# A change to a kernel

A Trainium2 kernel in Tile. Each change is traced through the code before it is run; then its result is given, and at the end why.

## The inputs

The reference program's inputs, by name, type and shape:

~~~text
x: float32 [8, 256, 512]
ctx_2048: float32 [8, 256, 512]
L0_xattn_Wq: float32 [512, 512]
L0_xattn_Wk: float32 [128, 512]
L0_xattn_Wv: float32 [128, 512]
L0_xattn_Wfc: float32 [512, 512]
L0_xattn_bfc: float32 [512]
L0_ffn_gate_w: float32 [32, 512]
L0_ffn_Wg: float32 [32, 512, 192]
L0_ffn_Wu: float32 [32, 512, 192]
L0_ffn_Wd: float32 [32, 192, 512]
L0_ffn_cWg: float32 [16, 512, 128]
L0_ffn_cWu: float32 [16, 512, 128]
L0_ffn_cWd: float32 [16, 128, 512]
~~~

## The kernel

This version passes the check below. Parts that the changes do not touch are left out, as marked.

~~~python
from functools import partial
from contextlib import ExitStack, nullcontext
import concourse.bass as bass
import concourse.tile as tile
from concourse import mybir
from concourse.ap import dram_disjoint_views
from concourse.masks import make_identity
from concourse._compat import with_exitstack
F32 = mybir.dt.float32
I32 = mybir.dt.int32
U32 = mybir.dt.uint32
AF = mybir.ActivationFunctionType
ALU = mybir.AluOpType
AX = mybir.AxisListType
P = 128
B, S, E = 8, 256, 512
HEADS, GROUPS, HD = 32, 8, 16
NT = B * S // P
KC = E // P
NE, NCH, TOPK = 32, 16, 4
SMALL_SCALE = 0.05
LN_EPS = 1e-5
AHEAD, AHEAD_OF = 2, B - 2
CAPS = [352] + [320] * 3 + [304] * 4 + [288] * 4 + [272] * 5 + [256] * 2 + [240] * 6
CAPS += [224] * 3 + [208, 192, 160, 128]
RANKS = [len(CAPS) - 1, len(CAPS) - 2] + list(range(len(CAPS) - 2))
SHARES = [CAPS[r] for r in RANKS]
NS = (max(CAPS) + P - 1) // P
HALF, QUARTER = P // 2, P // 4
DRAINS = (7, 15, 23)
WARM = 24
MAXT = B * S
NO_ONE = NS * P
class InOrder:
    def __init__(self, tc, engine):
        self.tc, self.engine, self.last = tc, engine, None
    def __getattr__(self, name):
        instruction = getattr(self.engine, name)
        def issue(*args, **kwargs):
            this = instruction(*args, **kwargs)
            if self.last is not None:
                self.tc.add_manual_dep(
                    this.ins, self.last.ins.name,
                    mybir.DependencyInfo(mybir.DependencyClass.NoSync, mybir.DependencyReason.SCHED_ONLY),
                    reason="its slot comes later",
                )
            self.last = this
            return this
        return issue
@with_exitstack
def xattn_moe(ctx: ExitStack, tc, x, ctxT, wqT, wkT, wvT, wfcT, bfc, gateT, wx, ws, out):
    nc = tc.nc
    pe, dve, act = (InOrder(tc, e) for e in (nc.tensor, nc.vector, nc.scalar))
    const = ctx.enter_context(tc.tile_pool(name="const", bufs=1))
    small = ctx.enter_context(tc.tile_pool(name="small", bufs=4))
    xn_all = nc.dram_tensor("xn_all", (B * S + NO_ONE, E), F32, kind="Internal").ap()
    lists = nc.dram_tensor("lists", (NE * MAXT, 2), F32, kind="Internal").ap()
    tbl_i = nc.dram_tensor("tbl_i", (P, 2), I32, kind="Internal").ap()
    tbl_f = nc.dram_tensor("tbl_f", (P, 1), F32, kind="Internal").ap()
    list_views = dram_disjoint_views(lists, NT * TOPK)
    ident = const.tile([P, P], F32, tag="ident", name="ident")
    make_identity(nc, ident)
    ones = const.tile([P, P], F32, tag="ones", name="ones")
    dve.memset(ones, 1.0)
    taken = const.tile([P, NE], F32, tag="taken", name="taken")
    dve.memset(taken, 0.0)
    block = const.tile([P, 2], F32, tag="block", name="block")
    free = const.tile([P, 2], F32, tag="free", name="free")
    ident_b = ident.rearrange("p (i r d) -> p i r d", r=2, d=HD)
    for r in range(2):
        dve.tensor_reduce(block[:, r : r + 1], ident_b[:, :, r, :], AX.XY, ALU.add)
        dve.tensor_reduce(free[:, r : r + 1], ident_b[:, :, 1 - r, 0], AX.X, ALU.add)
    mhalf = const.tile([P, 1], F32, tag="mhalf", name="mhalf")
    nc.gpsimd.memset(mhalf, -0.5)
    gate_sb = const.tile([P, KC, NE], F32, tag="gate", name="gate_sb")
    fills = []
    def counting(name, n, step, per_partition, base=0):
        i = const.tile([P, n], I32, tag=f"{name}_i", name=f"{name}_i")
        nc.gpsimd.iota(i, [[step, n]], base=base, channel_multiplier=per_partition)
        f = const.tile([P, n], F32, tag=f"{name}_f", name=f"{name}_f")
        fills.append(lambda: dve.tensor_copy(f, i))
        return i, f
    token_i = const.tile([P, NT], I32, tag="token", name="token_i")
    nc.gpsimd.iota(token_i, [[P, NT]], base=NO_ONE, channel_multiplier=1)
    _, part_f = counting("part", 1, 0, 1)
    _, col_f = counting("col", P, 1, 0)
    iota_e = col_f[:, :NE]
    _, base_f = counting("base", NE, MAXT, 0)
    _, edge_f = counting("edge", MAXT // P, P, 0)
    earlier = const.tile([P, P], F32, tag="earlier", name="earlier")
    fills.append(lambda: dve.tensor_scalar(earlier, col_f, part_f, None, ALU.is_gt))
    nothing = const.tile([P, E], F32, tag="nothing", name="nothing")
    ys = ctx.enter_context(tc.tile_pool(name="ys", bufs=1))
    ls = ctx.enter_context(tc.tile_pool(name="ls", bufs=6))
    no_one = const.tile([NE, NO_ONE, 2], F32, tag="no_one", name="no_one")
    caps = const.tile([P, NE], F32, tag="caps", name="caps")
    units = [
        [const.tile([P, NS * P], F32, tag=f"{n}{i}", name=f"{n}{i}") for n in "atb"]
        for i in range(2)
    ]
    def fill():
        for f in fills:
            f()
        for i in range(NE):
            if i == 0 or CAPS[i] != CAPS[i - 1]:
                nc.gpsimd.memset(caps[:, i:], float(CAPS[i]))
        for u in units[0] + units[1]:
            nc.gpsimd.memset(u, 0.0)
    def fill_blanks():
        dve.memset(nothing, 0.0)
        dve.memset(no_one, 0.0)
        nc.gpsimd.iota(
            no_one[:, :, 0].bitcast(I32), [[1, NO_ONE]], base=0, channel_multiplier=0
        )
    with ExitStack() as att:
        a6 = att.enter_context(tc.tile_pool(name="a6", bufs=6))
        aq = att.enter_context(tc.tile_pool(name="aq", bufs=3))
        a2 = att.enter_context(tc.tile_pool(name="a2", bufs=2))
        a1 = att.enter_context(tc.tile_pool(name="a1", bufs=1))
        a3 = att.enter_context(tc.tile_pool(name="a3", bufs=3))
        aw = att.enter_context(tc.tile_pool(name="aw", bufs=1))
        bw = att.enter_context(tc.tile_pool(name="bw", bufs=1))
        b3 = att.enter_context(tc.tile_pool(name="b3", bufs=3))
        b2 = att.enter_context(tc.tile_pool(name="b2", bufs=2))
        ax = att.enter_context(tc.tile_pool(name="ax", bufs=8))
        ps_s = att.enter_context(tc.tile_pool(name="ps_s", bufs=1, space=bass.MemoryType.PSUM))
        ps_t = att.enter_context(tc.tile_pool(name="ps_t", bufs=1, space=bass.MemoryType.PSUM))
        ps_m = att.enter_context(tc.tile_pool(name="ps_m", bufs=4, space=bass.MemoryType.PSUM))
        acc = {}
        def statistics(src, n):
            st = small.tile([P, 6], F32, tag="st", name=f"st{n}")
            latest["seen"] = dve.bn_stats(st, src)
            mv = small.tile([P, 2], F32, tag="mv", name=f"mv{n}")
            dve.bn_aggr(mv, st)
            ve = small.tile([P, 1], F32, tag="ve", name=f"ve{n}")
            dve.tensor_scalar(ve, mv[:, 1:2], LN_EPS, None, ALU.add)
            rstd = small.tile([P, 1], F32, tag="rstd", name=f"rstd{n}")
            latest["rstd"] = nc.gpsimd.tensor_tensor(rstd, ve, mhalf, ALU.pow)
            return mv, rstd
        def scaled(dst, src, of):
            mv, rstd = of
            latest["scaled"] = dve.tensor_scalar(
                dst, src, mv[:, 0:1], rstd, ALU.subtract, ALU.mult
            )
        later = []
        def hold(load):
            if passed:
                tc.add_manual_dep(
                    load.ins, passed[-1].ins.name,
                    mybir.DependencyInfo(mybir.DependencyClass.Sync, mybir.DependencyReason.DATA),
                    reason="earlier loads go first",
                )
        passed, latest = [], {}
        def load_x(b):
            for t in (2 * b, 2 * b + 1):
                acc[t] = ax.tile([P, E], F32, tag="acc", name=f"acc{t}")
                hold(nc.sync.dma_start(out=acc[t], in_=x[t * P : (t + 1) * P, :]))
        def load_ctx(b, queue=nc.sync):
            t = b3.tile([P, KC, S], F32, tag="ctx", name=f"ctx_{b}")
            latest["load"] = queue.dma_start(
                out=t, in_=ctxT[b].rearrange("p (kc n) -> p kc n", kc=KC)
            )
            return t
        wq_sb = bw.tile([P, KC, E], F32, tag="wq", name="wq_sb")
        wk_sb = bw.tile([P, KC, P], F32, tag="wk", name="wk_sb")
        wv_sb = bw.tile([P, KC, P], F32, tag="wv", name="wv_sb")
        wfc_sb = aw.tile([P, KC, E], F32, tag="wfc", name="wfc_sb")
        bfc_sb = aw.tile([P, E], F32, tag="bfc", name="bfc_sb")
        for t, queue in ((0, nc.sync), (1, nc.scalar)):
            acc[t] = ax.tile([P, E], F32, tag="acc", name=f"acc{t}")
# ... lines 171 to 174 left out
        with tc.issue_after(latest["load"].ins):
            act.activation(small.tile([P, 1], F32, tag="warm", name="warm"), ones[:, :1], AF.Exp)
        pm = ps_m.tile([P, KC, P], F32, tag="pm", name="pm_warm")
        for i in range(WARM):
            pe.transpose(pm[:, i % KC, :], ident, ident)
        mixers = [aw.tile([P, 2, GROUPS, 32], F32, tag=f"va{i}", name=f"va{i}") for i in range(3)]
        def clear_values():
            clear = nc.gpsimd.memset(mixers[0], 0.0)
            tc.add_manual_dep(
# ... lines 184 to 209 left out
        def norm(t):
            xns[t] = b2.tile([P, E], F32, tag=f"xn{t % 2}", name=f"xn_{t}")
            of = statistics(acc[t], f"a{t}")
            def scale():
                scaled(xns[t], acc[t], of)
                nc.gpsimd.tensor_tensor(acc[t], acc[t], bfc_sb, ALU.add)
            later.append(scale)
        def project(b):
            xT = b2.tile([P, KC, S], F32, tag="xT", name=f"xT_{b}")
            qT = [aq.tile([P, KC, S], F32, tag=f"qT{r}", name=f"qT_{b}_{r}") for r in range(2)]
            kT = a2.tile([P, 2, S], F32, tag="kT", name=f"kT_{b}")
            k1 = b3.tile([P, 2, S], F32, tag="k1", name=f"k1_{b}")
# ... lines 222 to 224 left out
            def turn_x(i):
                t = 2 * b + i
                pm = ps_m.tile([P, KC, P], F32, tag="pm", name=f"pmx_{t}")
                for c in range(KC):
                    pe.transpose(pm[:, c, :], xns[t][:, c * P : (c + 1) * P], ident)
                (dve.tensor_copy if t == 1 else act.copy)(xT[:, :, i * P : (i + 1) * P], pm)
            def keys():
                pm = ps_m.tile([P, S], F32, tag="pm", name=f"pmk_{b}")
# ... lines 233 to 240 left out
                def bare():
                    for r in range(2):
                        act.activation(kT[:, r, :], pm, AF.Copy, scale=block[:, r : r + 1])
                def with_ones():
                    act.activation(
                        k1[:, 0, :], pm, AF.Identity, scale=block[:, 0:1], bias=free[:, 0:1]
                    )
                    dve.tensor_scalar(
                        k1[:, 1, :], pm, block[:, 1:2], free[:, 1:2], ALU.mult, ALU.add
                    )
# ... lines 251 to 255 left out
            def values():
                pm = ps_m.tile([P, 2, P], F32, tag="pm", name=f"pmv_{b}")
                for i in range(2):
                    for kc in range(KC):
                        pe.matmul(
                            pm[:, i, :],
                            lhsT=c_sb[:, kc, i * P : (i + 1) * P],
                            rhs=wv_sb[:, kc, :],
                            start=(kc == 0),
                            stop=(kc == KC - 1),
                        )
                act.copy(v[:, :, :, :HD], pm.rearrange("p i (g d) -> p i g d", d=HD))
            def queries(c):
                pm = ps_m.tile([P, S], F32, tag="pm", name=f"pmq_{b}_{c}")
                for kc in range(KC):
                    pe.matmul(
                        pm,
                        lhsT=wq_sb[:, kc, c * P : (c + 1) * P],
                        rhs=xT[:, kc, :],
                        start=(kc == 0),
                        stop=(kc == KC - 1),
                    )
                for r in range(2):
                    act.activation(qT[r][:, c, :], pm, AF.Copy, scale=1.0 / HD**0.5)
# ... lines 280 to 285 left out
        def scores(k, i):
# ... lines 287 to 289 left out
            if i == 0:
                maxima[k] = a2.tile([P, 2, 2, 2, 4], F32, tag="mx", name=f"mx_{k}")
            home = ps_t if 8 * k + i < LAG and i % 2 else ps_s
            sc = home.tile([P, 2, 2, S], F32, tag="st" if home is ps_t else "sc", name=f"sc_{k}_{i}")
# ... lines 294 to 307 left out
        def shift(k):
# ... lines 309 to 311 left out
            pm = ps_m.tile([16, 2, P], F32, tag="pm", name=f"pmn_{k}")
# ... lines 313 to 316 left out
            mT = a2.tile([16, S], F32, tag="mT", name=f"mT_{k}")
# ... lines 318 to 325 left out
        def soft(k, i):
# ... lines 327 to 329 left out
            pT = a6.tile([P, 2, 2 * S], F32, tag="pT", name=f"pT_{k}_{i}")
            weights[k, r, kh, hf] = pT
            home = ps_s if 8 * k + i + LAG >= 16 * B and i % 2 else ps_t
            st = home.tile([P, 2, 2 * S], F32, tag="sc" if home is ps_s else "st", name=f"st_{k}_{i}")
# ... lines 334 to 344 left out
        def mix(k, r):
            b, c = divmod(k, 2)
            v = ready[b][3]
            po = ps_m.tile([P, 2 * S], F32, tag="pm", name=f"po_{k}_{r}")
# ... lines 349 to 357 left out
            turned = a2.tile([P, 2 * S // 32, 32], F32, tag="os", name=f"os_{k}_{r}")
            dve.transpose(turned.rearrange("p n g -> p (n g)"), po)
            def divide():
                if r == 0:
                    mixed[k] = a2.tile([P, 2 * S // 32, 2, HD], F32, tag="o", name=f"o_{k}")
                rr = small.tile([P, 2 * S // 32], F32, tag="rr", name=f"rr_{k}_{r}")
                dve.reciprocal(rr, turned[:, :, HD])
                dve.tensor_tensor(
                    mixed[k][:, :, r, :],
                    turned[:, :, :HD],
                    rr.unsqueeze(2).to_broadcast([P, 2 * S // 32, HD]),
                    ALU.mult,
                )
                if r:
                    later.append(back)
            def back():
                oT = a1.tile([P, 2, S], F32, tag=f"oT{c}", name=f"oT_{k}")
                dve.transpose(
                    oT.rearrange("p j q -> p (j q)"),
                    mixed.pop(k).rearrange("p n r d -> p (n r d)"),
                )
                mixed[b, "oT", c] = oT
            later.append(divide)
        def finish(t):
            box = {}
            tok = slice(t % 2 * P, t % 2 * P + P)
            def fc(h):
                half = slice(h * (E // 2), (h + 1) * (E // 2))
                pm = ps_m.tile([P, E // 2], F32, tag="pm", name=f"pmf_{t}_{h}")
# ... lines 387 to 397 left out
                row = box["row"] = a3.tile([P, E], F32, tag="row", name=f"row_{t}")
                def stats():
                    of = statistics(acc[t], f"f{t}")
                    act.dma_start(out=out[NO_ONE + t * P :][:P], in_=acc[t])
                    def scale():
                        scaled(row, acc[t], of)
                        later.append(
                            lambda: act.dma_start(out=xn_all[NO_ONE + t * P :][:P], in_=row)
                        )
                    later.append(scale)
                later.append(stats)
            def turn_h():
                pm = ps_m.tile([P, KC, P], F32, tag="pm", name=f"pmh_{t}")
                for c in range(KC):
                    pe.transpose(pm[:, c, :], box["row"][:, c * P : (c + 1) * P], ident)
                hT = a2.tile([P, KC, P], F32, tag="hT", name=f"hT_{t}")
                act.copy(hT, pm)
                box["hT"] = hT
            def route():
                pm = ps_m.tile([P, NE], F32, tag="pm", name=f"pmr_{t}")
# ... lines 418 to 425 left out
                lg = small.tile([P, NE], F32, tag="lg", name=f"lg_{t}")
                dve.tensor_copy(lg, pm)
                top = small.tile([P, 8], F32, tag="top", name=f"top_{t}")
                dve.max(top, lg)
                nmx = small.tile([P, 1], F32, tag="nmx", name=f"nmx_{t}")
                dve.tensor_scalar(nmx, top[:, 0:1], -1.0, None, ALU.mult)
                ex = small.tile([P, TOPK], F32, tag="ex", name=f"ex_{t}")
                wsum = small.tile([P, 1], F32, tag="wsum", name=f"wsum_{t}")
                hot = small.tile([P, TOPK, NE], F32, tag="hot", name=f"hot_{t}")
                sel = small.tile([P, NE], F32, tag="sel", name=f"sel_{t}")
                def select():
                    act.activation(ex, top[:, :TOPK], AF.Exp, bias=nmx, accum_out=wsum)
                    which = small.tile([P, 8], U32, tag="which", name=f"which_{t}")
                    dve.max_index(which, top, lg)
                    e4 = small.tile([P, TOPK], F32, tag="e4", name=f"e4_{t}")
                    dve.tensor_copy(e4, which[:, :TOPK])
                    dve.tensor_tensor(
                        hot,
                        e4.unsqueeze(2).to_broadcast([P, TOPK, NE]),
                        iota_e.unsqueeze(1).to_broadcast([P, TOPK, NE]),
                        ALU.is_equal,
                    )
                    dve.tensor_reduce(sel, hot.rearrange("p k e -> p e k"), AX.X, ALU.add)
                later.append(select)
                box.update(hot=hot, sel=sel, ex=ex, wsum=wsum)
            def place():
                hot, sel, ex = box["hot"], box["sel"], box["ex"]
                pm = ps_m.tile([P, NE], F32, tag="pm", name=f"pmp_{t}")
                pe.matmul(pm, lhsT=ones, rhs=taken, start=True, stop=False)
                pe.matmul(pm, lhsT=earlier, rhs=sel, start=False, stop=True)
                place = small.tile([P, NE], F32, tag="place", name=f"place_{t}")
                dve.tensor_tensor(place, pm, base_f, ALU.add)
                dve.tensor_tensor(taken, taken, sel, ALU.add)
                ent = small.tile([P, TOPK, 2], F32, tag="ent", name=f"ent_{t}")
# ... lines 460 to 462 left out
                rw = small.tile([P, 1], F32, tag="rw", name=f"rw_{t}")
# ... lines 464 to 468 left out
                slot = small.tile([P, TOPK], F32, tag="slot", name=f"slot_{t}")
                dve.tensor_reduce(slot, hot, AX.X, ALU.add)
                slot_i = small.tile([P, TOPK], I32, tag="slot_i", name=f"slot_i_{t}")
# ... lines 472 to 483 left out
        def ranked(name, took=None):
            pm = ps_m.tile([NE, 1], F32, tag="pm", name=f"pm_{name}")
# ... lines 486 to 488 left out
            pr = ps_m.tile([NE, NE], F32, tag="pm", name=f"pm_{name}s")
# ... lines 490 to 492 left out
            count = const.tile([NE, 1], F32, tag=name, name=name)
            dve.tensor_copy(count, pm)
            key = const.tile([NE, 1], F32, tag="key", name=f"key_{name}")
# ... lines 496 to 498 left out
            more = const.tile([NE, NE], F32, tag="more", name=f"more_{name}")
# ... lines 500 to 503 left out
            def rest():
                rank = const.tile([NE, 1], F32, tag="rank", name=f"rank_{name}")
                dve.tensor_reduce(rank, more, AX.X, ALU.add)
                at_rank = const.tile([NE, NE], F32, tag="at_rank", name=f"at_rank_{name}")
                dve.tensor_scalar(at_rank, iota_e[:NE], rank, None, ALU.is_equal)
                return count, rank, at_rank
            return rest
        first_ones = {}
        def count_ahead():
            first_ones["ranks"] = ranked("so_far")
        def rank_ahead():
            count, rank, at_rank = first_ones["ranks"]()
            done = const.tile([NE, 1], F32, tag="done", name="done_ahead")
            dve.tensor_scalar(done, rank, float(AHEAD), None, ALU.is_lt)
            dve.scalar_tensor_tensor(done, count, float(S), done, ALU.min, ALU.mult)
            took = const.tile([NE, NE], F32, tag="took", name="took")
            dve.tensor_scalar(took, ident[:NE, :NE], done, -1.0, ALU.mult, ALU.mult)
            first_ones.update(at_rank=at_rank, done=done, took=took)
        def choose_ahead():
            pm = ps_m.tile([1, NE], F32, tag="pm", name="pm_ahead")
            pe.matmul(pm, lhsT=part_f[:NE], rhs=first_ones["at_rank"], start=True, stop=True)
            order = const.tile([1, AHEAD], I32, tag="order_ahead", name="order_ahead")
            dve.tensor_copy(order, pm[:, :AHEAD])
            first_ones["order"] = order
        def fetch_ahead():
# ... lines 529 to 534 left out
            for n, e in enumerate(experts):
                li = const.tile([P, S // P, 2], F32, tag=f"li_ahead{n}", name=f"li_ahead{n}")
# ... lines 537 to 541 left out
            for n, e in enumerate(experts):
                def load(tile, source, lo, hi):
                    nc.sync.dma_start(
                        out=tile[:, : hi - lo],
                        in_=source[bass.ds(e, 1), :, lo:hi].rearrange("o p n -> (o p) n"),
                    )
                    return tile
                def flat(pool, tag, size, of):
                    return pool.tile([P, size], F32, tag=tag, name=f"{of}_ahead{n}")
# ... lines 551 to 574 left out
        def gather_ahead():
            for n in range(AHEAD):
                rows = [b2.tile([P, E], F32, tag=f"xn{j}", name=f"ahead{n}_{j}") for j in range(2)]
# ... lines 578 to 587 left out
        def ahead(n):
# ... lines 589 to 592 left out
            xT = [ax.tile([P, half, S], F32, tag="acc", name=f"xT_ahead{n}_0")]
            xT.append(
                nothing.rearrange("p (c n) -> p c n", c=half) if n
                else ax.tile([P, half, S], F32, tag="acc", name=f"xT_ahead{n}_1")
# ... lines 597 to 599 left out
            def turn(kc):
                pm = ps_m.tile([P, S], F32, tag="pm", name=f"pmt_ahead{n}_{kc}")
                for j in range(2):
                    pe.transpose(
                        pm[:, j * P : (j + 1) * P], rows[j][:, kc * P : (kc + 1) * P], ident
                    )
                dst = xT[kc // half][:, kc % half, :]
                if n or kc % 2:
                    act.copy(dst, pm)
                else:
                    dve.tensor_copy(dst, pm)
            def sum_of(name):
                if n:
                    return ps_m.tile([P, S], F32, tag="pm", name=f"pm_ahead{n}_{name}")
                if name in ("g", "us"):
                    pool, tag = (ps_s, "sc") if name == "g" else (ps_t, "st")
                    sums["home"] = pool.tile([P, 4, S], F32, tag=tag, name=f"home_{name}")
                return sums["home"][:, {"g": 0, "u": 1, "ug": 2, "gs": 3, "us": 0}[name], :]
            def product(name, cols):
                sums[name] = sum_of(name)
                for kc in range(KC):
                    pe.matmul(
                        sums[name], lhsT=cols[kc], rhs=xT[kc // half][:, kc % half, :],
                        start=(kc == 0), stop=(kc == KC - 1),
                    )
            def gated():
                sg = b3.tile([P, 2, S], F32, tag="k1", name=f"sg_ahead{n}")
                act.activation(sg[:, 0, :], sums["g"], AF.Silu)
                dve.tensor_tensor(a[:, :S], sg[:, 0, :], sums["u"], ALU.mult)
                steps["sg"] = sg
            def gated_tail():
                st = steps["sg"][:HALF, 1, :]
                act.activation(st, sums["ug"][HALF:], AF.Silu)
                for j in range(2):
                    tok = slice(j * P, (j + 1) * P)
                    dve.tensor_tensor(
                        at[j * HALF : (j + 1) * HALF, tok], st[:, tok], sums["ug"][:HALF, tok],
                        ALU.mult,
                    )
            def gated_small():
                ss = steps["sg"][:, 0, :]
                act.activation(ss, sums["gs"], AF.Silu)
                dve.scalar_tensor_tensor(
                    b[:, :S], ss, SMALL_SCALE, sums["us"], ALU.mult, ALU.mult
                )
            def second():
                toks = [slice(j * P, (j + 1) * P) for j in range(2)]
                py = [ps_m.tile([P, E], F32, tag="pm", name=f"py_ahead{n}_{j}") for j in range(2)]
# ... lines 648 to 655 left out
                for j in range(2):
                    y = ys.tile([P, E], F32, tag=f"y{n}{j}", name=f"y_ahead{n}_{j}")
# ... lines 658 to 670 left out
        LAG = 10
# ... lines 672 to 716 left out
        def put_off():
            now = later[:]
            later.clear()
            for step in now:
                step()
# ... lines 722 to 737 left out
        def run(s, what):
# ... lines 739 to 747 left out
            elif kind == "tile":
                norm(int(rest[0]))
            elif kind == "this":
                projects[b][rest[0]]()
            elif kind == "next":
                if b + 1 < B:
                    if b + 1 not in projects:
                        projects[b + 1] = project(b + 1)
                    projects[b + 1][rest[0]]()
            else:
                b -= {"done": 1, "late": 2}[kind]
                if 0 <= b < B:
                    t = 2 * b + int(rest[0])
                    if t not in finishes:
                        finishes[t] = finish(t)
                    finishes[t][rest[1]]()
        for s in range(16 * B + LAG + 1):
            k, i = divmod(s, 8)
            if s == 16 * B + LAG:
# ... lines 767 to 769 left out
                early[0]["us"]()
            if i == 0 and 0 < k <= 2 * B:
                shift(k - 1)
            if k < 2 * B:
# ... lines 774 to 778 left out
            for what in special.get(s, slots[slot]):
                if not (b == B and what.startswith("done")):
                    run(s, what)
            if s in idle:
                pm = ps_m.tile([P, KC, P], F32, tag="pm", name=f"idle_{s}")
                for c in range(idle[s]):
                    pe.transpose(pm[:, c % KC, :], ident, ident)
            if s == 18:
                fill_blanks()
                hold(nc.sync.dma_start(
                    out=lists.rearrange("(e n) c -> e n c", e=NE)[:, :NO_ONE, :], in_=no_one
                ))
                hold(nc.sync.dma_start(
                    out=lists.rearrange("(e n) c -> e n c", e=NE)[:, NO_ONE : NO_ONE + S, :],
                    in_=no_one[:, :S, :],
                ))
                hold(nc.sync.dma_start(
                    out=xn_all[:NO_ONE, :].rearrange("(j p) r -> p j r", p=P),
                    in_=nothing.unsqueeze(1).to_broadcast([P, NS, E]),
                ))
            if s in do_ahead:
                with tc.issue_after(latest["moved"].ins), tc.issue_after(latest["rstd"].ins):
                    do_ahead[s]()
            if slot == 4 and b + 2 < B:
                load_x(b + 2)
                ctxs[b + 2] = load_ctx(b + 2)
                hold(latest["load"])
        last = [finish(t) for t in (NT - 2, NT - 1)]
        def ending(i, name):
            last[i][name]()
            put_off()
            put_off()
# ... lines 811 to 826 left out
        for step in early[1]["turn"][2:]:
            step()
        assert not later
        count, _, at_rank = ranked("count", first_ones["took"])()
        pm = ps_m.tile([1, NE], F32, tag="pm", name="pm_order")
        pe.matmul(pm, lhsT=part_f[:NE], rhs=at_rank, start=True, stop=True)
        pr = ps_m.tile([1, NE], F32, tag="pm", name="pm_begin")
        pe.matmul(pr, lhsT=first_ones["done"], rhs=at_rank, start=True, stop=True)
        order = const.tile([1, NE], I32, tag="order", name="order")
        dve.tensor_copy(order, pm)
        begin_f = const.tile([1, NE], F32, tag="begin_f", name="begin_f")
        dve.tensor_copy(begin_f, pr)
        dve.scalar_tensor_tensor(begin_f, pm, float(MAXT), begin_f, ALU.mult, ALU.add)
        begin = const.tile([1, NE], I32, tag="begin", name="begin")
# ... lines 841 to 854 left out
    wts = ctx.enter_context(tc.tile_pool(name="wts", bufs=4, reuse_waits="tile"))
    m1 = ctx.enter_context(tc.tile_pool(name="m1", bufs=1, reuse_waits="tile"))
    m2 = ctx.enter_context(tc.tile_pool(name="m2", bufs=2, reuse_waits="tile"))
    m3 = ctx.enter_context(tc.tile_pool(name="m3", bufs=3, reuse_waits="tile"))
    m6 = ctx.enter_context(tc.tile_pool(name="m6", bufs=6, reuse_waits="tile"))
    ps_x = ctx.enter_context(tc.tile_pool(name="ps_x", bufs=2, reuse_waits="tile", space=bass.MemoryType.PSUM))
    ps_u = ctx.enter_context(tc.tile_pool(name="ps_u", bufs=3, reuse_waits="tile", space=bass.MemoryType.PSUM))
    ps_y = ctx.enter_context(tc.tile_pool(name="ps_y", bufs=3, reuse_waits="tile", space=bass.MemoryType.PSUM))
    def large_of(e_r, n):
        wm = wts.tile([P, 5 * E], F32, tag="wm", name=f"wm_{n}")
        load = nc.sync.dma_start(out=wm, in_=wx[bass.ds(e_r, 1), :, :].rearrange("o p n -> (o p) n"))
        if n == 1:
            tc.add_manual_dep(
                load.ins, gathers[1].ins.name,
                mybir.DependencyInfo(mybir.DependencyClass.Sync, mybir.DependencyReason.DATA),
                reason="the rows go first",
            )
        return wm
    def small_of(e_r, n):
        sm = wts.tile([P, 3 * E], F32, tag="sm", name=f"sm_{n}")
        loads.append(nc.sync.dma_start(out=sm, in_=ws[bass.ds(e_r, 1), :, :].rearrange("o p n -> (o p) n")))
        return sm
    def weights_of(e_r, n):
        return large_of(e_r, n), small_of(e_r, n)
    def list_of(entries, n, ns, few=False):
        li = ls.tile([P, NS + 1, 2], F32, tag="li", name=f"li_{n}")
        held["lists", n] = nc.sync.dma_start(
            out=li[:, :ns, :], in_=entries.rearrange("(j p) c -> p j c", p=P)
        )
        if few:
            nc.sync.dma_start(out=li[HALF:, NS, :], in_=entries[(ns - 1) * P :][:HALF])
        return li
    gathers = {}
    def tokens_of(li, n, ns):
        rows = m3.tile([P, NS, E], F32, tag="rows", name=f"rows_{n}")
        for j in range(ns):
            gathers[n] = nc.gpsimd.indirect_dma_start(
                out=rows[:, j, :],
                out_offset=None,
                in_=xn_all,
                in_offset=bass.IndirectOffsetOnAxis(ap=li[:, j, 0:1].bitcast(I32), axis=0),
            )
        return rows
    def tiles_of(w):
        sizes = [min(P, w - i) for i in range(0, w, P)]
        lots = [
            "" if m > HALF or len(sizes) == 1 else "few" if m > QUARTER else "very few"
            for m in sizes
        ]
        full = lots.count("")
        for j in range(full - full % 2):
            lots[j] = "second" if j % 2 else "first"
        return list(zip(sizes, lots))
    def turned(n, rows, ns):
        xT = m2.tile([P, KC, NS * P], F32, tag="xT", name=f"exT_{n}")
        def chunk(kc):
            pt = ps_x.tile([P, NS * P], F32, tag="pt", name=f"ept_{n}_{kc}")
            for j in range(ns):
                tensor.transpose(
                    pt[:, j * P : (j + 1) * P], rows[:, j, kc * P : (kc + 1) * P], ident
                )
            if kc % 2:
                nc.scalar.copy(xT[:, kc, : ns * P], pt[:, : ns * P])
            else:
                nc.vector.tensor_copy(xT[:, kc, : ns * P], pt[:, : ns * P])
        return xT, chunk
    def inner(n, xT, wm, sm, acts, w, between=lambda kc: None):
        a, at, b = acts
        up = wm[:, : 3 * E].rearrange("p (kc n) -> p kc n", kc=KC)
        us = sm[:, : 2 * E].rearrange("p (kc n) -> p kc n", kc=KC)
        def product(cols, name):
            pu = ps_u.tile([P, NS * P], F32, tag="pu", name=f"pu_{n}_{name}")
            for kc in range(KC):
                tensor.matmul(
                    pu[:, :w], lhsT=cols(kc), rhs=xT[:, kc, :w],
                    start=(kc == 0), stop=(kc == KC - 1),
                )
            return pu
        g = product(lambda kc: up[:, kc, 0:P], "g")
        sg = m3.tile([P, NS * P], F32, tag="sg", name=f"sg_{n}")
        nc.scalar.activation(sg[:, :w], g[:, :w], AF.Silu)
        between(0)
        u = product(lambda kc: up[:, kc, P : 2 * P], "u")
        nc.vector.tensor_tensor(a[:, :w], sg[:, :w], u[:, :w], ALU.mult)
        between(1)
        ug = product(lambda kc: up[:, kc, 2 * P : 3 * P], "ug")
        st = m3.tile([HALF, NS * P], F32, tag="st", name=f"st_{n}")
        nc.scalar.activation(st[:, :w], ug[HALF:, :w], AF.Silu)
        for j, (m, lot) in enumerate(tiles_of(w)):
            tok = slice(j * P, j * P + m)
            half = slice(HALF, P) if lot == "second" else slice(0, HALF)
            nc.vector.tensor_tensor(at[half, tok], st[:, tok], ug[:HALF, tok], ALU.mult)
        between(2)
        g = product(lambda kc: us[:, kc, 0:P], "gs")
        sg = m3.tile([P, NS * P], F32, tag="sg", name=f"ss_{n}")
        nc.scalar.activation(sg[:, :w], g[:, :w], AF.Silu)
        between(3)
        u = product(lambda kc: us[:, kc, P : 2 * P], "us")
        nc.vector.scalar_tensor_tensor(
            b[:, :w], sg[:, :w], SMALL_SCALE, u[:, :w], ALU.mult, ALU.mult
        )
    def down(n, acts, wm, sm, li, weight, w):
        a, at, b = acts
        wa, wt, wb = wm[:, 3 * E : 4 * E], wm[:, 4 * E :], sm[:, 2 * E :]
        stores = []
        py = {}
        tiles = tiles_of(w)
        def evict(j):
            m, lot = tiles[j]
            y = m6.tile([P, E], F32, tag="y", name=f"y_{n}_{j}")
            if lot == "few":
                y2 = m2.tile([HALF, E], F32, tag="y2", name=f"y2_{n}_{j}")
# ... lines 967 to 972 left out
            elif lot == "very few":
                y2 = m2.tile([QUARTER, E], F32, tag="y2", name=f"y2_{n}_{j}")
# ... lines 975 to 993 left out
        for j, (m, lot) in enumerate(tiles):
            tok = slice(j * P, (j + 1) * P)
            py[j] = ps_y.tile([P, E], F32, tag="py", name=f"py_{n}_{j}")
# ... lines 997 to 1030 left out
    def beyond():
        ps = m1.tile([NE, NE], F32, tag="tmp", name="tmp")
        nc.vector.tensor_tensor(ps, at_rank, caps[:NE], ALU.mult)
        has = m1.tile([NE, 4], F32, tag="has", name="has")
# ... lines 1035 to 1039 left out
        over = m1.tile([NE, 1], F32, tag="over", name="over")
        nc.vector.tensor_tensor(over, has[:, 1:2], has[:, 2:3], ALU.subtract)
        steps = MAXT // P
        edge = m1.tile([NE, steps], F32, tag="edge", name="edge")
        nc.vector.tensor_scalar(edge, edge_f[:NE], over, None, ALU.is_lt)
        extra = m1.tile([NE, 1], F32, tag="extra", name="extra")
        nc.vector.tensor_reduce(extra, edge, AX.X, ALU.add)
        pm = ps_x.tile([NE, 1], F32, tag="pt", name="pm_first")
        nc.tensor.matmul(pm, lhsT=earlier[:NE, :NE], rhs=extra, start=True, stop=True)
        nc.vector.tensor_copy(has[:, 3:4], pm)
        ends_at = m1.tile([NE, 1], F32, tag="ends_at", name="ends_at")
        nc.vector.tensor_tensor(ends_at, has[:, 3:4], extra, ALU.add)
        pm = ps_x.tile([P, 1], F32, tag="pt", name="pm_total")
        nc.tensor.matmul(pm, lhsT=ones[:NE], rhs=extra, start=True, stop=True)
        total = m1.tile([P, 1], I32, tag="total", name="total")
        nc.vector.tensor_copy(total, pm)
        whose = m1.tile([NE, P], F32, tag="whose", name="whose")
# ... lines 1057 to 1060 left out
        pm = ps_x.tile([P, 4], F32, tag="pt", name="pm_whose")
        nc.tensor.matmul(pm, lhsT=whose, rhs=has, start=True, stop=True)
        of = m1.tile([P, 4], F32, tag="of", name="of")
        nc.vector.tensor_copy(of, pm)
        lo = m1.tile([P, 2], F32, tag="lo", name="lo")
# ... lines 1066 to 1069 left out
        nc.vector.scalar_tensor_tensor(
            lo[:, 1:2], of[:, 1:2], float(P), lo[:, 0:1], ALU.subtract, ALU.min
        )
        ended = m1.tile([P, 1], F32, tag="ended", name="ended")
        nc.vector.tensor_tensor(ended, lo[:, 0:1], lo[:, 1:2], ALU.subtract)
        pair_i = m1.tile([P, 2], I32, tag="pair_i", name="pair_i")
# ... lines 1076 to 1079 left out
        nc.vector.tensor_copy(pair_i[:, 1:2], lo[:, 1:2])
        nc.sync.dma_start(out=tbl_f, in_=ended)
        nc.sync.dma_start(out=tbl_i, in_=pair_i)
        line = m1.tile([1, P, 2], I32, tag="line", name="line")
        nc.sync.dma_start(out=line, in_=tbl_i.rearrange("(o n) c -> o n c", o=1))
        return total, line
    ns_of = [(c + P - 1) // P for c in SHARES]
    held = {}
    loads = []
    def numbers(i):
        with tc.issue_after(loads[-1].ins) if i > 3 else nullcontext():
            held["expert", i] = nc.sync.value_load(
                order[0:1, RANKS[i] : RANKS[i] + 1], min_val=0, max_val=NE - 1
            )
            held["row", i] = nc.sync.value_load(
                begin[0:1, RANKS[i] : RANKS[i] + 1], min_val=0, max_val=NE * MAXT - NS * P
            )
    def fetch_list(i):
        if i < NE:
            if i > 3:
                numbers(i)
            held["list", i] = list_of(
                lists[bass.ds(held["row", i], ns_of[i] * P), :], i, ns_of[i],
                tiles_of(SHARES[i])[-1][1] == "few",
            )
    def fetch_weights(i):
        if i < NE:
            held["weights", i] = weights_of(held["expert", i], i)
    def fetch_tokens(i):
        if i < NE:
            held["tokens", i] = tokens_of(held["list", i], i, ns_of[i])
    before = []
    def in_turn(stores):
        for j, s in enumerate(stores):
            for t in stores[:j]:
                tc.declare_no_dep(s.ins, t.ins, reason="different tokens")
            for t in before:
                tc.add_manual_dep(
                    s.ins, t.ins.name,
                    mybir.DependencyInfo(mybir.DependencyClass.Sync, mybir.DependencyReason.DATA),
                    reason="the same tokens",
                )
        before[:] = stores
    def behind(instruction):
        return tc.issue_after(instruction.ins)
    def add_ahead(n):
        in_turn([
            nc.gpsimd.indirect_dma_start(
                out=out,
                out_offset=bass.IndirectOffsetOnAxis(
                    ap=first_ones["li", n][:, j, 0:1].bitcast(I32), axis=0
                ),
                in_=y,
                in_offset=None,
                compute_op=ALU.add,
            )
            for j, y in enumerate(first_ones["y", n])
        ])
    for i in range(4):
# ... lines 1139 to 1141 left out
    fetch_tokens(0)
    with behind(held["lists", 3]):
        fetch_weights(0)
    fetch_tokens(1)
    fetch_weights(1)
    fetch_weights(2)
    tensor = pe
    now = turned(0, held["tokens", 0], ns_of[0])
    for kc in range(KC):
        now[1](kc)
    with behind(gathers[1]):
        fetch_tokens(2)
    with behind(gathers[2]):
        add_ahead(0)
    with behind(before[-1]):
        fetch_tokens(3)
    with behind(gathers[3]):
        add_ahead(1)
    for i in range(NE):
        if i > 0:
            fetch_tokens(i + 3)
        fetch_weights(i + 3)
        fetch_list(i + 4)
        wm, sm = held["weights", i]
        acts = units[i % 2]
        tensor = nc.tensor if i else pe
        if i + 1 < NE:
            then = turned(i + 1, held["tokens", i + 1], ns_of[i + 1])
            inner(i, now[0], wm, sm, acts, SHARES[i], then[1])
        else:
            inner(i, now[0], wm, sm, acts, SHARES[i])
        now = then
        li = held["list", i]
        with behind(gathers[min(i + 3, NE - 1)]):
            stores = down(i, acts, wm, sm, li, lambda j: li[:, j, 1:2], SHARES[i])
        in_turn(stores)
        if i in DRAINS:
            with behind(stores[-1]):
                nc.gpsimd.drain()
        if i == 2:
            total, line = beyond()
    n_extra = nc.values_load(total[0:1, 0:1], min_val=0, max_val=TOPK * NT)
    with tc.For_i(0, n_extra, 1) as i:
        at = line.rearrange("o n c -> o (n c)")
        e_r = nc.sync.value_load(at[:, bass.ds(i * 2, 1)], min_val=0, max_val=NE - 1)
        row_r = nc.sync.value_load(
            at[:, bass.ds(i * 2 + 1, 1)], min_val=0, max_val=NE * MAXT - P
        )
        li = list_of(lists[bass.ds(row_r, P), :], "l", 1)
        wm, sm = weights_of(e_r, "l")
        rows = tokens_of(li, "l", 1)
        ed = m1.tile([P, 1], F32, tag="led", name="led")
        nc.sync.dma_start(out=ed, in_=tbl_f[bass.ds(i, 1), :].to_broadcast([P, 1]))
        weight = m1.tile([P, 1], F32, tag="weight", name="weight")
        nc.vector.scalar_tensor_tensor(
            weight, part_f, ed, li[:, 0, 1:2], ALU.is_ge, ALU.mult
        )
        xT, chunk = turned("l", rows, 1)
        for kc in range(KC):
            chunk(kc)
        inner("l", xT, wm, sm, units[0], P)
        last = down("l", units[0], wm, sm, li, lambda j: weight, P)
        for t in before:
            tc.add_manual_dep(
                last[0].ins, t.ins.name,
                mybir.DependencyInfo(mybir.DependencyClass.Sync, mybir.DependencyReason.DATA),
                reason="the same tokens",
            )
def kernel(**inputs):
    import numpy as np
    import concourse.bacc as bacc
    from concourse.bass_utils import run_bass_kernel_spmd
    def turned(a):
        return np.ascontiguousarray(np.asarray(a).T)
    def heads(a, *order):
        a = a.reshape(E, 4, 2, 2, 2, HD)
        return np.ascontiguousarray(a.transpose(order).reshape(E, E))
    def rows_first(a):
        n, _, w = a.shape
        return a.reshape(n, KC, P, w).transpose(0, 2, 1, 3)
    def chunks(a):
        flat = rows_first(a.reshape(-1, E, a.shape[-1]))
        return np.ascontiguousarray(flat.reshape(*a.shape[:-2], P, -1))
    def first_layer(*blocks):
        return rows_first(np.concatenate(blocks, axis=2)).reshape(NE, P, -1)
# ... lines 1227 to 1231 left out
    given = {
        "x": np.ascontiguousarray(np.asarray(inputs["x"]).reshape(B * S, E)),
        "ctxT": chunks(np.asarray(inputs["ctx_2048"]).transpose(0, 2, 1)),
        "wqT": chunks(
            heads(turned(inputs["L0_xattn_Wq"]), 0, 3, 4, 1, 2, 5)
            .reshape(E, 2, E // 2).transpose(1, 0, 2)
        ),
        "wkT": chunks(turned(inputs["L0_xattn_Wk"])),
        "wvT": chunks(turned(inputs["L0_xattn_Wv"])),
        "wfcT": chunks(turned(heads(np.asarray(inputs["L0_xattn_Wfc"]), 0, 3, 4, 1, 2, 5))),
        "bfc": np.ascontiguousarray(inputs["L0_xattn_bfc"]),
        "gateT": chunks(turned(inputs["L0_ffn_gate_w"])),
        "wx": np.ascontiguousarray(
            np.concatenate([large, d[:, :P], np.tile(d[:, P:], (1, 2, 1))], axis=2)
# ... lines 1246 to 1250 left out
    for name, a in given.items():
        arrays[f"in_{name}_dram"] = a
        args.append(
            nc.dram_tensor(
# ... lines 1255 to 1257 left out
    args.append(nc.dram_tensor("out_dram", (B * S + NO_ONE, E), F32, kind="ExternalOutput").ap())
# ... lines 1259 to 1263 left out
~~~

## The check

Each version is built for the chip and then run in the instruction-level simulator with its race detector on. The run must end, and the outputs must be finite and agree with the reference within bounds. A version can fail by a data race, a semaphore race, a deadlock, NaN or inf, wrong values, a read of memory that it has not written, or a refusal by the build. The simulator fills memory that was never written with NaN and refuses most reads of bytes that still belong to an earlier tile. Tile gives a tile its slot at its first write; tiles of one tag take their slots in the order in which the code first writes them, while other ready work may be reordered; a deadlock over slots is found when the kernel is built.

## Change 1, to the kernel above

~~~diff
--- before.py
+++ after.py
@@ -9,6 +9,7 @@
 F32 = mybir.dt.float32
 I32 = mybir.dt.int32
 U32 = mybir.dt.uint32
+U16 = mybir.dt.uint16
 AF = mybir.ActivationFunctionType
 ALU = mybir.AluOpType
 AX = mybir.AxisListType
@@ -27,10 +28,13 @@
 SHARES = [CAPS[r] for r in RANKS]
 NS = (max(CAPS) + P - 1) // P
 HALF, QUARTER = P // 2, P // 4
+FIRST_TURNED = 6
 DRAINS = (7, 15, 23)
 WARM = 24
 MAXT = B * S
 NO_ONE = NS * P
+def halves_of(a):
+    return a.bitcast(U16).rearrange("p (n two) -> p two n", two=2)
 class InOrder:
     def __init__(self, tc, engine):
         self.tc, self.engine, self.last = tc, engine, None
@@ -54,6 +58,7 @@
     const = ctx.enter_context(tc.tile_pool(name="const", bufs=1))
     small = ctx.enter_context(tc.tile_pool(name="small", bufs=4))
     xn_all = nc.dram_tensor("xn_all", (B * S + NO_ONE, E), F32, kind="Internal").ap()
+    xn_split = nc.dram_tensor("xn_split", (B * S + NO_ONE, 2 * E), U16, kind="Internal").ap()
     lists = nc.dram_tensor("lists", (NE * MAXT, 2), F32, kind="Internal").ap()
     tbl_i = nc.dram_tensor("tbl_i", (P, 2), I32, kind="Internal").ap()
     tbl_f = nc.dram_tensor("tbl_f", (P, 1), F32, kind="Internal").ap()
@@ -92,6 +97,8 @@
     nothing = const.tile([P, E], F32, tag="nothing", name="nothing")
     ys = ctx.enter_context(tc.tile_pool(name="ys", bufs=1))
     ls = ctx.enter_context(tc.tile_pool(name="ls", bufs=6))
+    a3 = ctx.enter_context(tc.tile_pool(name="a3", bufs=4))
+    last_splits = []
     no_one = const.tile([NE, NO_ONE, 2], F32, tag="no_one", name="no_one")
     caps = const.tile([P, NE], F32, tag="caps", name="caps")
     units = [
@@ -117,7 +124,6 @@
         aq = att.enter_context(tc.tile_pool(name="aq", bufs=3))
         a2 = att.enter_context(tc.tile_pool(name="a2", bufs=2))
         a1 = att.enter_context(tc.tile_pool(name="a1", bufs=1))
-        a3 = att.enter_context(tc.tile_pool(name="a3", bufs=3))
         aw = att.enter_context(tc.tile_pool(name="aw", bufs=1))
         bw = att.enter_context(tc.tile_pool(name="bw", bufs=1))
         b3 = att.enter_context(tc.tile_pool(name="b3", bufs=3))
@@ -401,9 +407,22 @@
                     act.dma_start(out=out[NO_ONE + t * P :][:P], in_=acc[t])
                     def scale():
                         scaled(row, acc[t], of)
-                        later.append(
-                            lambda: act.dma_start(out=xn_all[NO_ONE + t * P :][:P], in_=row)
-                        )
+                        def split(engine):
+                            rows = xn_split[NO_ONE + t * P :][:P]
+                            engine.dma_start(out=rows[:, :E], in_=row[:, : E // 2].bitcast(U16))
+                            halves = a3.tile([P, E], U16, tag="split", name=f"split_{t}")
+                            engine.copy(
+                                halves.rearrange("p (two n) -> p two n", two=2),
+                                halves_of(row[:, E // 2 :]),
+                            )
+                            engine.dma_start(out=rows[:, E:], in_=halves)
+                        def store():
+                            act.dma_start(out=xn_all[NO_ONE + t * P :][:P], in_=row)
+                            if t < NT - 4:
+                                later.append(partial(split, act))
+                            else:
+                                last_splits.append(partial(split, nc.scalar))
+                        later.append(store)
                     later.append(scale)
                 later.append(stats)
             def turn_h():
@@ -796,6 +815,10 @@
                     out=xn_all[:NO_ONE, :].rearrange("(j p) r -> p j r", p=P),
                     in_=nothing.unsqueeze(1).to_broadcast([P, NS, E]),
                 ))
+                hold(nc.sync.dma_start(
+                    out=xn_split[:NO_ONE, :].rearrange("(j p) r -> p j r", p=P),
+                    in_=nothing.bitcast(U16).unsqueeze(1).to_broadcast([P, NS, 2 * E]),
+                ))
             if s in do_ahead:
                 with tc.issue_after(latest["moved"].ins), tc.issue_after(latest["rstd"].ins):
                     do_ahead[s]()
@@ -886,12 +909,16 @@
         return li
     gathers = {}
     def tokens_of(li, n, ns):
+        split = n != "l" and n >= FIRST_TURNED
         rows = m3.tile([P, NS, E], F32, tag="rows", name=f"rows_{n}")
+        if split:
+            rows = rows.rearrange("p j n -> p (j n)").bitcast(U16)
+            rows = rows.rearrange("p (j n) -> p j n", j=NS)
         for j in range(ns):
             gathers[n] = nc.gpsimd.indirect_dma_start(
                 out=rows[:, j, :],
                 out_offset=None,
-                in_=xn_all,
+                in_=xn_split if split else xn_all,
                 in_offset=bass.IndirectOffsetOnAxis(ap=li[:, j, 0:1].bitcast(I32), axis=0),
             )
         return rows
@@ -905,18 +932,30 @@
         for j in range(full - full % 2):
             lots[j] = "second" if j % 2 else "first"
         return list(zip(sizes, lots))
-    def turned(n, rows, ns):
+    def turn_halves(rows, n, w):
+        halves = m2.tile([P, KC, NS * P], U16, tag="halves", name=f"halves_{n}")
+        for j, (m, _) in enumerate(tiles_of(w)):
+            held["turned", n] = nc.sync.dma_start(
+                out=halves[:, :, j * P : j * P + m], in_=rows[:m, j, E:], transpose=True
+            )
+        return halves
+    def turned(n, rows, ns, w, halves=None):
         xT = m2.tile([P, KC, NS * P], F32, tag="xT", name=f"exT_{n}")
         def chunk(kc):
+            copy = nc.scalar.copy if kc % 2 else nc.vector.tensor_copy
+            if kc >= KC // 2 and halves is not None:
+                copy(
+                    halves_of(xT[:, kc, :w]),
+                    halves.rearrange("p (two c) n -> p c two n", two=2)[:, kc - KC // 2, :, :w],
+                )
+                return
             pt = ps_x.tile([P, NS * P], F32, tag="pt", name=f"ept_{n}_{kc}")
             for j in range(ns):
+                part = rows[:, j, :] if halves is None else rows[:, j, :E].bitcast(F32)
                 tensor.transpose(
-                    pt[:, j * P : (j + 1) * P], rows[:, j, kc * P : (kc + 1) * P], ident
-                )
-            if kc % 2:
-                nc.scalar.copy(xT[:, kc, : ns * P], pt[:, : ns * P])
-            else:
-                nc.vector.tensor_copy(xT[:, kc, : ns * P], pt[:, : ns * P])
+                    pt[:, j * P : (j + 1) * P], part[:, kc * P : (kc + 1) * P], ident
+                )
+            copy(xT[:, kc, : ns * P], pt[:, : ns * P])
         return xT, chunk
     def inner(n, xT, wm, sm, acts, w, between=lambda kc: None):
         a, at, b = acts
@@ -1108,6 +1147,10 @@
     def fetch_tokens(i):
         if i < NE:
             held["tokens", i] = tokens_of(held["list", i], i, ns_of[i])
+    def turn_tokens(i):
+        if FIRST_TURNED <= i < NE:
+            with behind(held["lists", min(i + 2, NE - 1)]):
+                held["halves", i] = turn_halves(held["tokens", i], i, SHARES[i])
     before = []
     def in_turn(stores):
         for j, s in enumerate(stores):
@@ -1146,7 +1189,7 @@
     fetch_weights(1)
     fetch_weights(2)
     tensor = pe
-    now = turned(0, held["tokens", 0], ns_of[0])
+    now = turned(0, held["tokens", 0], ns_of[0], SHARES[0])
     for kc in range(KC):
         now[1](kc)
     with behind(gathers[1]):
@@ -1160,13 +1203,18 @@
     for i in range(NE):
         if i > 0:
             fetch_tokens(i + 3)
-        fetch_weights(i + 3)
         fetch_list(i + 4)
+        turn_tokens(i + 2)
+        with behind(held["turned", i + 2]) if FIRST_TURNED <= i + 2 < NE - 1 else nullcontext():
+            fetch_weights(i + 3)
         wm, sm = held["weights", i]
         acts = units[i % 2]
         tensor = nc.tensor if i else pe
         if i + 1 < NE:
-            then = turned(i + 1, held["tokens", i + 1], ns_of[i + 1])
+            then = turned(
+                i + 1, held["tokens", i + 1], ns_of[i + 1], SHARES[i + 1],
+                held.get(("halves", i + 1)),
+            )
             inner(i, now[0], wm, sm, acts, SHARES[i], then[1])
         else:
             inner(i, now[0], wm, sm, acts, SHARES[i])
@@ -1175,6 +1223,9 @@
         with behind(gathers[min(i + 3, NE - 1)]):
             stores = down(i, acts, wm, sm, li, lambda j: li[:, j, 1:2], SHARES[i])
         in_turn(stores)
+        for _ in range(min(len(last_splits), 1 + i // 2)):
+            with behind(stores[-1]):
+                last_splits.pop(0)()
         if i in DRAINS:
             with behind(stores[-1]):
                 nc.gpsimd.drain()
@@ -1196,7 +1247,7 @@
         nc.vector.scalar_tensor_tensor(
             weight, part_f, ed, li[:, 0, 1:2], ALU.is_ge, ALU.mult
         )
-        xT, chunk = turned("l", rows, 1)
+        xT, chunk = turned("l", rows, 1, P)
         for kc in range(KC):
             chunk(kc)
         inner("l", xT, wm, sm, units[0], P)
~~~

### Trace

1. The hunks, in order.
- `U16`, `FIRST_TURNED = 6` and `halves_of` are new. `halves_of` turns n fp32 into a `[p, 2, n]` view of 16-bit halves.
- DRAM `xn_split` is `(2432, 1024)` U16.
- Pool `a3` moves to the outer context with `bufs=4`. The list `last_splits` is new.
- `finish`: `store` and `split` follow `scale`. A new tag `split` in `a3` is `[P, 512]` U16.
- Step 18: a zero fill of `xn_split[:NO_ONE]` from `nothing`.
- `tokens_of`: for n >= 6 the gather reads `xn_split` through a U16 view of `rows`.
- `turn_halves` is new, with tag `halves` in `m2`. `turned` gets `w` and `halves`.
- `turn_tokens` is new. The main loop runs list, turn, then weights behind the turn. `last_splits` drains after the stores.

2. Layout of a split row. `rows[:, :E]` receives `row[:, : E // 2].bitcast(U16)`, which is 512 words holding floats 0..255 unchanged. `halves` is written as `p (two n)` with n = 256 from `halves_of(row[:, E // 2 :])`, a `[P, 2, 256]` view. Words 512..767 are therefore the low halves of floats 256..511, and words 768..1023 are the high halves. Both sides of each DMA are U16 with 512 columns, so no cast takes place on the ACT queue.

3. Does a ScalarE copy of raw 16-bit words keep them? The Trainium skill's ScalarE page gives FP32 internal compute. An unsigned integer up to 65535 is exact in fp32, and both sides are U16, so the value returns unchanged. The words are read as integers and not as bf16, so no bit pattern can become a NaN. VectorE is also fp32 inside and exact below 2^24. Both operands are in SBUF, so the PSUM rule on narrow writes does not apply.

4. Gather view. `rows` is `[P, 3, 512]` F32, flattened to 1536, bitcast to 3072 U16 and split with j = 3 into 1024 each. `rows[:, j, :]` has 1024 words, matching the row of `xn_split`. The index still counts whole rows on axis 0, and both DRAM tensors have `B * S + NO_ONE` rows.

5. Who writes `xn_split` before the first gather from it? Rows 0..383 come from the fill at s == 18, after `fill_blanks()` has set `nothing` to zero. Tiles t = 0..11 go through `later.append(partial(split, act))`. Tiles 12..15 go to `last_splits`. The drain count is `min(len, 1 + i // 2)`:
- i = 0: min(4, 1) = 1.
- i = 1: min(3, 1) = 1.
- i = 2: min(2, 2) = 2, which leaves the list empty.
The first split gather is n = 6, called by `fetch_tokens(i + 3)` at i = 3. All sixteen writes are traced before it, and Tile orders the DRAM read after them.

6. Does the extra `later` stage break `assert not later`? The old chain was `stats`, `scale`, store. For t >= 12, `store` appends to `last_splits`, so the chain has the same depth. For t < 12 there is one more stage, and the finishing of t = 10 and 11 ("done" or "late" of block 5) is far from the end, so later calls to `put_off` run it. The calls of `ending` are left out, but its printed depth serves tiles 14 and 15 as before.

7. Can the rows be overwritten or can their slots deadlock? Tag `row` has 4 slots. Rows 12, 13, 14 and 15 stay until their splits at i = 0..2. Row 15 takes the slot of row 11, whose split is traced earlier, and no row 16 is printed. The pool now lives in `ctx`, so closing `att` does not free these bytes before the deferred reads. With three slots, row 15 would have needed row 12 free, and `bufs=4` closes that. Earlier, row t needs the split of t-4, two batches back and therefore earlier on the in-order ACT stream. Part of `fetch_ahead` is left out, so any use of this tag there cannot be judged. Tag `split` has 4 slots, each freed by its own DMA.

8. Space. In attention `a3` goes from 6 KiB to 4*2 + 4*1 = 12 KiB. Visible pools at that stage: `a6` 24, `aq` 24, `ax` 16, `a2` about 18, `a1` 4, `aw` 16, `bw` 12, `b3` 18, `b2` 16, `a3` 12, together 160. Constants, units, `ys`, `small` and lists add about 31, giving roughly 191 KiB against about 208. In the expert stage, `wts` 64, `m2` 12 + 6 + 4, `m3` 27, `m6` 12, `a3` 12 and about 31 of constants give near 168 KiB. Neither is within 5 KiB of the limit.

9. The DMA transpose. `rows[:m, j, E:]` is `[m, 512]` U16 and the destination `halves[:, :, j*P : j*P+m]` is `[128, 4, m]`. The Trainium skill's DMA page asks for HWDGE, an SBUF destination, a 2-byte dtype, a partition count that is a multiple of 16 and 32-byte alignment. The queue is `nc.sync`. The shares give last tiles of 96, 64, 48, 32, 16, 112, 96, 80, 64, 32 and 128, all multiples of 16. The source byte offset is 2048j + 1024 and the destination offset is 768c + 256j, both multiples of 32. That page names bf16 and fp16; U16 is the same width, and the printed code cannot show whether the builder takes it by width.

10. Could two transpose streams corrupt each other? Every `transpose=True` printed is on `nc.sync`, and the gathers do not transpose. One stream remains.

11. Index check of the result. With out[p, c, n] = in[n, 128c + p], c = 0, 1 are the low halves of chunks 2, 3 and c = 2, 3 the high halves. `"p (two c) n -> p c two n"` indexed by `kc - KC // 2` picks low and high for chunk kc. The destination `halves_of(xT[:, kc, :w])` is `[P, 2, w]`, low first. For w = 272 the tile writes cover 0..127, 128..255 and 256..271, exactly :w. Matmuls read `xT[:, kc, :w]`, so the unwritten tail is not read. Chunks 0 and 1 use `rows[:, j, :E].bitcast(F32)`, 256 floats, and still copy all `ns * P`.

12. Keys and first trips. i = 3: `turn_tokens(5)` does nothing. i = 4: `fetch_list(8)` sets `held["lists", 8]`, then `turn_tokens(6)` uses min(8, 31) = 8; tokens 6 exist from i = 3. Weights 7 go behind `held["turned", 6]`. i = 5: `turned(6, ...)` gets `halves` 6. Middle, i = 15: lists 19, halves 17, weights 18. i = 28: `i + 2 = 30 < 31` gives behind turned 30 for weights 31. i = 29: turn 31 behind lists 31; the weights call is empty. Every key exists.

13. Is there a cycle over slots? `halves_8` at i = 6 needs `halves_6`, read in `inner(5)`. `rows_9` needs `rows_6`, released by its DMA transposes at i = 4 and PE at i = 5. Weights i+3 need the slot of i-1, finished in the preceding trip. List i+4 needs list i-2, whose stores sit behind gather i+1, and that gather needs only older work. `numbers(i + 4)` now follows `loads[-1]`, small weights i+2, so it points backward. All edges point backward in the trace.

14. The splits inside `behind(stores[-1])` run on ScalarE while the stores are on GpSimd, so that block adds no edge. Their order against the gather rests on step 5's DRAM dependency. In the `"l"` loop `split` is false and `halves` is None, so it reads `xn_all`, which is still stored.

15. Forecast. No fault is found. The riskiest new access is the U16 crossbar transpose from SBUF into `[128, 4, m]`. The sizes and alignments of step 9 close it apart from the builder's handling of the dtype and the three-dimensional output. The first read of `xn_split` closes by the drain count 1, 1, 2 ahead of gather 6. A pass is expected, with refusal by the build as the leading alternative.

Verdict before the run: it passes the check (chance of passing: 77 in 100).

### Result

The version passed the check.

## Why change 1 passed

A near version read memory that it had not written, or went out of bounds:

~~~text
RuntimeError: Attempt to read data for DRAM tensor xn_split accessed memory that's uninitialized
~~~

From that version to this one:

~~~diff
--- before.py
+++ after.py
@@ -98,5 +98,5 @@
     ys = ctx.enter_context(tc.tile_pool(name="ys", bufs=1))
     ls = ctx.enter_context(tc.tile_pool(name="ls", bufs=6))
-    a3 = ctx.enter_context(tc.tile_pool(name="a3", bufs=3))
+    a3 = ctx.enter_context(tc.tile_pool(name="a3", bufs=4))
     last_splits = []
     no_one = const.tile([NE, NO_ONE, 2], F32, tag="no_one", name="no_one")
@@ -419,5 +419,5 @@
                         def store():
                             act.dma_start(out=xn_all[NO_ONE + t * P :][:P], in_=row)
-                            if t < NT - 3:
+                            if t < NT - 4:
                                 later.append(partial(split, act))
                             else:
@@ -1219,6 +1219,4 @@
         else:
             inner(i, now[0], wm, sm, acts, SHARES[i])
-        if last_splits and i:
-            last_splits.pop(0)()
         now = then
         li = held["list", i]
@@ -1226,4 +1224,7 @@
             stores = down(i, acts, wm, sm, li, lambda j: li[:, j, 1:2], SHARES[i])
         in_turn(stores)
+        for _ in range(min(len(last_splits), 1 + i // 2)):
+            with behind(stores[-1]):
+                last_splits.pop(0)()
         if i in DRAINS:
             with behind(stores[-1]):
~~~

The rule comes from the code and the message: every row that a split gather can read must be written by code placed before that gather. The first such gather is n = 6, traced by `fetch_tokens(i + 3)` at the head of trip i = 3. Tiles 12 to 15 are split late, through `last_splits`. `for _ in range(min(len(last_splits), 1 + i // 2)):` empties the list of four at i = 0, 1 and 2, taking 1, 1 and 2. All tile splits and the fill of `xn_split[:NO_ONE]` are therefore placed before gather 6.

The near version used `if t < NT - 3:`, so tiles 13, 14 and 15 waited, and `if last_splits and i:` took one each at i = 1, 2 and 3. The third came after `inner` in trip 3, behind `fetch_tokens(6)` in the code, so no dependency could make the gather wait for tile 15. The message says `xn_split` was read while uninitialized. It names no instruction, but gather 6 is the only split gather that the code places before the last held split.

Keeping all four tiles held at once takes a fourth `row` slot, since with three slots row 15 would wait for row 12's split. `bufs=4` gives it. The variant with four held tiles and `bufs=3` is not run.

The trace in hindsight. The forecast was right, and step 5 decided it: four held tiles, drained 1, 1, 2, before `fetch_tokens(6)`. The near version, with its last pop at i = 3, confirms that this was the risk. Step 7's slot count of rows 12 to 15 also recounts. The result settles step 9's doubt for the builder and simulator: the U16 transpose into three dimensions is accepted. The Trainium skill names bf16 and fp16 as the 2-byte types, so a chip run of U16 stays not run. Step 14's "the stores are on GpSimd" rests on the left-out body of `down`, and step 13's store order leans on the same lines. Step 6 leans on `ending`, and step 7 marks `fetch_ahead` as unseen.

To carry over. When writes to a DRAM scratch tensor are deferred into a later loop and drained a few per trip, count the trip that places the last write against the trip that places the first gather, including their order inside one trip. Count also the tiles held until then against the `bufs` of their tag.
